# A change to a kernel

A Trainium2 kernel in raw Bass. Each change is traced through the code before it is run; then its result is given, and at the end why.

## The inputs

From the reference program:

~~~python
kernel_name = 'mk_gnn_preln_d4_gnn_r16_1c521f'
~~~

The reference program's inputs, by name, type and shape:

~~~text
x: float32 [3125, 256]
src: int32 [103125]
dst: int32 [103125]
edge_attr_18: float32 [103125, 18]
edge_attr_64: float32 [103125, 64]
edge_type_8: int32 [103125]
edge_weight: float32 [103125]
L0_gnn_Wqkv: float32 [256, 512]
L0_gnn_bqkv: float32 [512]
L0_gnn_Wk_rpe: float32 [18, 128]
L0_gnn_bk_rpe: float32 [128]
L0_gnn_Wq_rpe: float32 [18, 128]
L0_gnn_bq_rpe: float32 [128]
L1_gnn_Wq: float32 [256, 256]
L1_gnn_bq: float32 [256]
L1_gnn_Wk: float32 [256, 256]
L1_gnn_bk: float32 [256]
L1_gnn_Wv: float32 [256, 256]
L1_gnn_bv: float32 [256]
L1_gnn_We: float32 [64, 32]
L1_gnn_be: float32 [32]
L1_gnn_Wo: float32 [256, 256]
L1_gnn_bo: float32 [256]
L1_gnn_ln1_g: float32 [256]
L1_gnn_ln1_b: float32 [256]
L1_gnn_ln2_g: float32 [256]
L1_gnn_ln2_b: float32 [256]
L1_gnn_W1: float32 [256, 1024]
L1_gnn_b1: float32 [1024]
L1_gnn_W2: float32 [1024, 256]
L1_gnn_b2: float32 [256]
L1_gnn_alpha: float32 [1]
L1_gnn_beta: float32 [1]
L2_gnn_weight: float32 [8, 256, 256]
L2_gnn_gamma: float32 [256]
L2_gnn_beta: float32 [256]
L3_gnn_W: float32 [256, 256]
L3_gnn_attn_l: float32 [4, 64]
L3_gnn_attn_r: float32 [4, 64]
L3_gnn_bias: float32 [256]
~~~

## The kernel

This version passes the check below. Parts that the changes do not touch are left out, as marked.

~~~python
from contextlib import ExitStack, contextmanager
import concourse.bass as bass
from concourse import mybir
F32 = mybir.dt.float32
BF16 = mybir.dt.bfloat16
I32 = mybir.dt.int32
ALU = mybir.AluOpType
ACT = mybir.ActivationFunctionType
AX_X = mybir.AxisListType.X
P = 128
N, DIM, E = 3125, 256, 103125
NB = -(-N // P)
NR = NB * P
LAST = N - (NB - 1) * P
G = 8
T = 816
STEPS = T // G
EP = T * P
TB = -(-T // P)
TLAST = T - (TB - 1) * P
MAIN = 800
REST = E - MAIN * P
# ... lines 23 to 27 left out
ONE, SEG, KEY, IDX, IDX_REL, WEIGHT = range(6)
# ... lines 29 to 34 left out
        self.q_width, self.kv_width, self.koff = q_width, kv_width, koff
        self.out_width = DIM + 2 * heads
        self.msg_width = DIM + heads
@contextmanager
def phase(nc, label):
    sems = []
    with ExitStack() as ctx:
        class Ph:
            @staticmethod
            def sbuf(name, shape, dt=F32):
                return ctx.enter_context(nc.sbuf_tensor(f"{label}_{name}", shape, dt))
            @staticmethod
            def sem(name):
                s = nc.alloc_semaphore(f"{label}_{name}")
                sems.append(s)
                return s
            @staticmethod
            def block():
                return nc.Block()
        yield Ph
        nc.clear_and_free_semaphores(sems)
        nc.all_engine_barrier()
def bc(ap, n):
    return ap.unsqueeze(len(ap.shape)).to_broadcast([*ap.shape, n])
def repeated(eng, count):
    yield 0
    with eng.Fori(1, count) as step:
        yield step
def build_constants(nc, C):
    with phase(nc, "const") as ph:
        pool_step = ph.sem("pool_step")
        with ph.block() as block:
            @block.gpsimd
            def _(pool):
                n = [0]
                def link(ins):
                    n[0] += 1
                    ins.then_inc(pool_step, 1)
                    pool.wait_ge(pool_step, n[0])
                for ident in (C.ident, C.ident_b):
                    link(pool.memset(ident[:], 0.0))
                    link(pool.affine_select(out=ident[:], in_=ident[:], compare_op=ALU.not_equal, fill=1.0,
                                            base=0, pattern=[[-1, P]], channel_multiplier=1))
                for tri, sign in ((C.lower, 1), (C.upper, -1)):
                    link(pool.memset(tri[:], 1.0))
                    link(pool.affine_select(out=tri[:], in_=tri[:], compare_op=ALU.is_gt, fill=0.0,
                                            base=0, pattern=[[-sign, P]], channel_multiplier=sign))
                link(pool.memset(C.ones[:], 1.0))
                link(pool.memset(C.zeros[:], 0.0))
                link(pool.memset(C.zeros_b[:], 0.0))
                link(pool.iota(C.iota_i[:], pattern=[[1, P]], base=0, channel_multiplier=0))
                link(pool.tensor_copy(C.iota[:], C.iota_i[:]))
                link(pool.tensor_copy(C.iota_b[:], C.iota[:]))
def sort_edges(nc, C, O, label, key_dram, other_dram, attr_dram, type_dram, weight_dram):
    A, W = O.attrs, O.width
    rel = type_dram is not None
    ps = C.psum
    with phase(nc, label) as ph:
        key_i = ph.sbuf("key_i", [P, T], I32)
        idx_i = ph.sbuf("idx_i", [P, T], I32)
        hi_i = ph.sbuf("hi_i", [P, T], I32)
        lo_i = ph.sbuf("lo_i", [P, T], I32)
        hi_b = ph.sbuf("hi_b", [P, T], BF16)
        lo_b = ph.sbuf("lo_b", [P, T], BF16)
        seg_f = ph.sbuf("seg_f", [P, T])
        if rel:
            type_i = ph.sbuf("type_i", [P, T], I32)
            rel_i = ph.sbuf("rel_i", [P, T], I32)
            weight = ph.sbuf("weight", [P, T])
        hot_hi = ph.sbuf("hot_hi", [P, 2, G, NB], BF16)
        hot_lo = ph.sbuf("hot_lo", [P, 2, G, P], BF16)
        hot_hi_t = ph.sbuf("hot_hi_t", [NB, 2, G, P])
        hist = ph.sbuf("hist", [NB, P])
        cum = ph.sbuf("cum", [NB, P])
        before_row = ph.sbuf("before_row", [NB, 1])
        starts = ph.sbuf("starts", [NB, P])
        table = ph.sbuf("table", [NB, 2, P])
        junk = ph.sbuf("junk", [P, 2, G, P], BF16)
        base = ph.sbuf("base", [P, 2, G])
        rank = ph.sbuf("rank", [P, 2, G])
# ... lines 115 to 120 stand in the diff
        loaded = ph.sem("loaded")
        dve_step = ph.sem("dve_step")
        split = ph.sem("split")
        hist_ready = ph.sem("hist_ready")
        hist_used = [ph.sem(f"hist_used{b}") for b in range(2)]
        sums = ph.sem("sums")
        starts_ready = ph.sem("starts_ready")
        with ph.block() as block:
            loads = [(key_i, key_dram), (idx_i, other_dram)]
            if rel:
                loads += [(type_i, type_dram), (weight, weight_dram)]
            @block.gpsimd
            def _(pool):
                pool.memset(key_i[:], N).then_inc(filled, 1)
                pool.memset(idx_i[:], N).then_inc(filled, 1)
                if rel:
                    pool.memset(type_i[:], 0).then_inc(filled, 1)
                    pool.memset(weight[:], 0.0).then_inc(filled, 1)
                pool.memset(rec[:], 0.0).then_inc(filled, 1)
                pool.memset(seg_prev[:], 0.0).then_inc(filled, 1)
                pool.memset(seg_head[:], 0.0).then_inc(filled, 1)
            @block.sync
            def _(sp):
                sp.wait_ge(filled, len(loads) + 3)
                for tile, dram in loads:
                    sp.dma_start(tile[:, 0:MAIN], dram[0:MAIN * P].rearrange("(p j) -> p j", j=MAIN)).then_inc(loaded, 16)
                    rest = dram[MAIN * P:MAIN * P + RCOL * P].rearrange("(g p o) -> g p o", p=P, o=1)
                    for g in range(RCOL):
                        sp.dma_start(tile[:, MAIN + g:MAIN + g + 1], rest[g]).then_inc(loaded, 16)
                    sp.dma_start(tile[0:RLAST, MAIN + RCOL:MAIN + RCOL + 1],
                                 dram[E - RLAST:E].rearrange("(p o) -> p o", o=1)).then_inc(loaded, 16)
            @block.vector
            def _(dve):
                n = [0]
                def link(ins):
                    n[0] += 1
                    ins.then_inc(dve_step, 1)
                    dve.wait_ge(dve_step, n[0])
                dve.wait_ge(loaded, 16 * len(loads) * (RCOL + 2))
                link(dve.tensor_scalar(hi_i[:], key_i[:], 7, None, ALU.arith_shift_right))
                link(dve.tensor_scalar(lo_i[:], key_i[:], P - 1, None, ALU.bitwise_and))
                link(dve.tensor_copy(hi_b[:], hi_i[:]))
                link(dve.tensor_copy(lo_b[:], lo_i[:]))
                link(dve.tensor_scalar(seg_f[:], key_i[:], 1.0, None, ALU.add))
                if rel:
                    link(dve.scalar_tensor_tensor(out=rel_i[:], in0=idx_i[:], scalar=8.0, in1=type_i[:],
                                                  op0=ALU.mult, op1=ALU.add))
                dve.memset(rec[:, :, :, A + ONE:A + ONE + 1], 1.0)
        with ph.block() as block:
            @block.vector
            def _(dve):
                for j in repeated(dve, STEPS // 2):
                    for b in range(2):
                        dve.wait_ge(hist_used[b], j)
                        cols = bass.ds(j * (2 * G) + b * G, G)
                        dve.tensor_tensor(hot_hi[:, b], C.iota_b[:, 0:NB].unsqueeze(1).to_broadcast([P, G, NB]),
                                          bc(hi_b[:, cols], NB), ALU.is_equal).then_inc(hist_ready, 1)
                        dve.tensor_tensor(hot_lo[:, b], C.iota_b[:].unsqueeze(1).to_broadcast([P, G, P]),
                                          bc(lo_b[:, cols], P), ALU.is_equal).then_inc(hist_ready, 1)
                dve.wait_ge(sums, 1)
                dve.tensor_copy(hist[:], ps[0:NB, 0, 0:P]).then_inc(dve_step, 1)
                done = 6 + rel
                dve.wait_ge(dve_step, done)
                dve.tensor_tensor_scan(cum[:], C.ones[0:NB, :], hist[:], 0.0, ALU.mult, ALU.add).then_inc(starts_ready, 1)
                dve.wait_ge(sums, 2)
                dve.tensor_copy(before_row[:], ps[0:NB, 1, 0:1]).then_inc(dve_step, 1)
                dve.wait_ge(dve_step, done + 1)
                dve.scalar_tensor_tensor(out=starts[:], in0=cum[:], scalar=before_row[:], in1=hist[:],
                                         op0=ALU.add, op1=ALU.subtract).then_inc(starts_ready, 1)
                dve.wait_ge(sums, 3)
                dve.tensor_scalar(O.home_i[:], ps[:, 2, 0:NB], float(EP - 1), None, ALU.min)
                dve.tensor_scalar(O.has_edges[:], ps[:, 2, P:P + NB], 0.0, None, ALU.is_gt)
            @block.tensor
            def _(pe):
                pe.matmul(ps[0:NB, 0, 0:P], C.zeros_b[:, 0:NB], C.zeros_b[:], start=True, stop=False,
                          skip_group_check=True)
                for j in repeated(pe, STEPS // 2):
                    for b in range(2):
                        pe.wait_ge(hist_ready, j * 4 + 2 * b + 2)
                        for c in range(G):
                            last = pe.matmul(ps[0:NB, 0, 0:P], hot_hi[:, b, c, :], hot_lo[:, b, c, :],
                                             start=False, stop=False, skip_group_check=True)
                        last.then_inc(hist_used[b], 1)
                pe.matmul(ps[0:NB, 0, 0:P], C.zeros_b[:, 0:NB], C.zeros_b[:], start=False, stop=True,
                          skip_group_check=True).then_inc(sums, 1)
                pe.wait_ge(starts_ready, 1)
                pe.matmul(ps[0:NB, 1, 0:1], C.upper[0:NB, 0:NB], cum[:, P - 1:P], start=True, stop=True).then_inc(sums, 1)
                pe.wait_ge(starts_ready, 2)
# ... lines 209 to 220 stand in the diff
        table_moved = ph.sem("table_moved")
# ... lines 222 to 236 stand in the diff
                    sp.wait_ge(scattered[b], j * P)
                    if not tail:
                        sp.dma_start(rec[:, b, :, 0:A], attr_main[:, bass.ds(j * (2 * G) + b * G, G), :]).then_inc(attrs_in[b], 16)
                    elif b == 0:
                        sp.dma_start(rec[:, b, 0:RCOL, 0:A],
                                     attr_dram[MAIN * P:MAIN * P + RCOL * P, :].rearrange("(g p) a -> p g a", p=P)).then_inc(attrs_in[b], 16)
                        sp.dma_start(rec[0:RLAST, b, RCOL, 0:A], attr_dram[E - RLAST:E, :]).then_inc(attrs_in[b], 16)
                steps(sp, body)
            @block.gpsimd
            def _(pool):
                def body(j, b, tail):
                    pool.wait_ge(words_ready, j * 2 + b + 1)
                    pool.wait_ge(attrs_in[b], (j + (2 if tail and b == 0 else 0 if tail else 1)) * 16)
                    pool.wait_ge(pos_ready, j * 2 + b + 1)
                    pool.sem_inc(scatters_begun, 1)
                    for c in range(G):
                        pool.indirect_dma_start(O.rec, bass.IndirectOffsetOnAxis(ap=pos_i[:, b, c:c + 1], axis=0),
                                                rec[:, b, c, :], None).then_inc(scattered[b], 16)
                steps(pool, body)
                for b in range(2):
                    pool.wait_ge(scattered[b], (STEPS // 2) * P)
# ... lines 258 to 340 stand in the diff
        with ph.block() as block:
            seg_word = O.rec.rearrange("(t q) w -> q t w", q=P)[:, :, A + SEG]
            @block.sync
            def _(sp):
                with nc.allow_non_contiguous_dma(reason="one word per tile"):
                    for t0, tile, q, lag in ((0, seg_head, 0, 0), (0, seg_prev, P - 1, 1)):
                        for k in range(TB):
                            first, last = max(k * P - lag, 0), min((k + 1) * P, T) - lag
                            p0 = lag if k == 0 else 0
                            sp.dma_start(tile[p0:p0 + last - first, k:k + 1],
                                         seg_word[q, first:last].rearrange("(t o) -> t o", o=1)).then_inc(head_in, 16)
            @block.vector
            def _(dve):
                dve.wait_ge(head_in, 16 * 2 * TB)
                dve.tensor_tensor(seg_prev[:], seg_prev[:], seg_head[:], ALU.is_equal).then_inc(cont_step, 1)
                dve.wait_ge(cont_step, 1)
                dve.tensor_tensor(O.cont_key[:], seg_prev[:], seg_head[:], ALU.mult).then_inc(cont_step, 1)
                dve.wait_ge(cont_rows, 1)
                dve.tensor_copy(O.cont_row[:, 0:512], ps[0:16, 0, :]).then_inc(cont_step, 1)
                dve.tensor_copy(O.cont_row[:, 512:TB * P], ps[0:16, 1, 0:TB * P - 512]).then_inc(cont_step, 1)
                dve.memset(O.cont_pen[:], -BIG).then_inc(cont_step, 1)
                dve.wait_ge(cont_step, 5)
                dve.tensor_tensor(O.cont_pen[:, 1:TB * P], O.cont_row[:, 1:TB * P], O.cont_row[:, 0:TB * P - 1],
                                  ALU.not_equal).then_inc(cont_step, 1)
                dve.wait_ge(cont_step, 6)
                dve.tensor_scalar(O.cont_pen[:, 1:TB * P], O.cont_pen[:, 1:TB * P], -BIG, None, ALU.mult)
            @block.tensor
            def _(pe):
                pe.wait_ge(cont_step, 2)
                for k in range(TB):
                    last = pe.matmul(ps[0:16, k // 4, P * (k % 4):P * (k % 4) + P],
                                     O.cont_key[:, k:k + 1].to_broadcast([P, 16]), C.ident[:], start=True, stop=True)
                last.then_inc(cont_rows, 1)
class Consts:
    pass
def make_constants(nc, ctx):
    def sb(name, shape, dt=F32):
        return ctx.enter_context(nc.sbuf_tensor(name, shape, dt))
    C = Consts()
    C.psum = ctx.enter_context(nc.psum_tensor("banks", [P, 8, 512], F32))
    C.ident, C.ident_b = sb("ident", [P, P]), sb("ident_b", [P, P], BF16)
    C.lower, C.upper = sb("lower", [P, P]), sb("upper", [P, P])
    C.ones, C.zeros = sb("ones", [P, P]), sb("zeros", [P, P])
    C.zeros_b = sb("zeros_b", [P, P], BF16)
    C.iota, C.iota_i, C.iota_b = sb("iota", [P, P]), sb("iota_i", [P, P], I32), sb("iota_b", [P, P], BF16)
    return C
def make_order(nc, ctx, label, attrs, width):
    def sb(name, shape, dt=F32):
        return ctx.enter_context(nc.sbuf_tensor(f"{label}_{name}", shape, dt))
    O = Order(attrs, width)
    O.rec = nc.dram_tensor(f"{label}_records", (EP, width), F32, kind="Internal").ap()
    O.home_i, O.has_edges = sb("home", [P, NB], I32), sb("has_edges", [P, NB])
    O.cont_key, O.cont_row, O.cont_pen = sb("cont_key", [P, TB]), sb("cont_row", [16, TB * P]), sb("cont_pen", [16, TB * P + 1])
    return O
def edge_layer(nc, C, L, label, tabs, weights):
    kind, H, O, koff = L.kind, L.heads, L.order, L.koff
    W, MW, ps = O.width, L.msg_width, C.psum
    attr_layer = kind in (0, 1)
    word0 = 0 if attr_layer else O.attrs
    RW = W - word0
    seg, key, idx = (O.attrs - word0 + w for w in (SEG, KEY, IDX_REL if kind == 2 else IDX))
    K = O.attrs + 1
    KW = {0: DIM, 1: DIM // L.heads if H else 0}.get(kind, 0)
    HG = G * H
    dh = DIM // H if H else 0
    gathers = 1 if kind == 2 else 2
    with phase(nc, label) as ph:
        rec = ph.sbuf("rec", [P, 2, G, RW])
        reci = rec[:].bitcast(I32)
        kv = ph.sbuf("kv", [P, 2, G, koff + MW])
        q = ph.sbuf("q", [P, 2, G, L.q_width]) if L.q_width else None
        same = ph.sbuf("same", [P, 2, G, P])
        outs = ph.sbuf("outs", [P, 2, G, L.out_width])
        if attr_layer:
            w_attr = ph.sbuf("w_attr", [K, KW])
            attr_t = ph.sbuf("attr_t", [K, G, P])
            prod = ph.sbuf("prod", [P, G, L.q_width])
        if H:
            score = ph.sbuf("score", [P, G, H])
            seg_wide = ph.sbuf("seg_wide", [P, G, H])
# ... lines 421 to 460 left out
        def at(j, b):
            return lambda k, o: j * (2 * k) + (b * k + o)
        with ph.block() as block:
            @block.sync
            def _(sp):
# ... lines 466 to 472 left out
                records = O.rec.rearrange("(t p) w -> p t w", p=P)
                for j in repeated(sp, STEPS // 2):
                    for b in range(2):
                        sp.wait_ge(summed[b], j * G)
                        sp.dma_start(rec[:, b], records[:, bass.ds(j * (2 * G) + b * G, G), word0:W]).then_inc(rec_in[b], 16)
            @block.gpsimd
            def _(pool):
                for j in repeated(pool, STEPS // 2):
                    for b in range(2):
                        pool.wait_ge(rec_in[b], j * 16 + 16)
                        pool.sem_inc(gathers_begun, 1)
                        for c in range(G):
                            pool.indirect_dma_start(kv[:, b, c, 0:L.kv_width], None, tabs[0],
                                                    bass.IndirectOffsetOnAxis(ap=reci[:, b, c, idx:idx + 1], axis=0)
                                                    ).then_inc(gathered[b][c // 4], 16)
                            if gathers == 2:
                                pool.indirect_dma_start(q[:, b, c, :], None, tabs[1],
                                                        bass.IndirectOffsetOnAxis(ap=reci[:, b, c, key:key + 1], axis=0)
                                                        ).then_inc(gathered[b][c // 4], 16)
            @block.tensor
            def _(pe):
                if attr_layer:
                    pe.wait_ge(weights_in, 32 * len(weights))
                for j in repeated(pe, STEPS // 2):
                    for b in range(2):
                        n = at(j, b)
                        pe.wait_ge(rec_in[b], j * 16 + 16)
                        for h in range(2):
                            pe.wait_ge(same_done[h], n(1, 0))
                            for c in range(4):
                                last = pe.matmul(ps[:, 3 + 2 * h, P * c:P * c + P],
                                                 rec[:, b, 4 * h + c, seg:seg + 1].to_broadcast([P, P]), C.ident[:],
                                                 start=True, stop=True)
                            last.then_inc(same_keys, 1)
                        if H:
                            pe.wait_ge(max_copied, n(1, 0))
                            pe.wait_ge(seg_wide_done, n(1, 1))
                            pe.matmul(ps[0:HG, 4, 0:P], seg_wide[:].rearrange("p g h -> p (g h)"), C.ident[:],
                                      start=True, stop=True).then_inc(seg_turned, 1)
                        for h in range(2 if attr_layer else 0):
                            pe.wait_ge(attr_copied, n(2, h))
                            for c in range(4):
                                last = pe.transpose(ps[0:K, 0, P * c:P * c + P], rec[:, b, 4 * h + c, 0:K], C.ident[:])
# ... lines 516 to 530 left out
                        if H:
                            pe.wait_ge(score_done, n(1, 1))
                            pe.sem_inc(turns_begun, 1)
                            pe.transpose(ps[0:HG, 4, P:2 * P], score[:].rearrange("p g h -> p (g h)"), C.ident[:]).then_inc(score_turned, 1)
                            pe.wait_ge(exp_done, n(1, 1))
                            pe.sem_inc(turns_begun, 1)
                            pe.transpose(ps[:, 4, 2 * P:2 * P + HG], expo[:], C.ident[0:HG, 0:HG])
                            pe.transpose(ps[:, 4, 3 * P:3 * P + HG], seg_max[:], C.ident[0:HG, 0:HG]).then_inc(exp_turned, 1)
# ... lines 539 to 549 left out
            def _(dve):
# ... lines 551 to 554 left out
                for j in repeated(dve, STEPS // 2):
                    for b in range(2):
                        n = at(j, b)
# ... lines 558 to 562 left out
                        if H:
                            dve.wait_ge(rec_in[b], j * 16 + 16)
                            dve.tensor_copy(seg_wide[:], rec[:, b, :, seg:seg + 1].to_broadcast([P, G, H])).then_inc(seg_wide_done, 1)
                        dve.wait_ge(summed[b], j * G)
                        for h in range(2):
                            dve.wait_ge(same_keys, n(2, h + 1))
                            dve.tensor_tensor(same[:, b, 4 * h:4 * h + 4, :], ps[:, 3 + 2 * h, :].rearrange("p (c e) -> p c e", c=4),
                                              rec[:, b, 4 * h:4 * h + 4, seg:seg + 1].to_broadcast([P, 4, P]),
# ... lines 571 to 586 left out
                        if kind == 1:
                            dve.wait_ge(attr_mult, n(1, 1))
                            for h in range(2):
# ... lines 590 to 593 left out
                                ins = dve.tensor_tensor(k4, e4.unsqueeze(2).to_broadcast([P, 4, H, KW]), k4, ALU.add)
                                link(ins)
                            dve.sem_inc(attr_used[0], 1)
                        if attr_layer:
# ... lines 598 to 602 left out
                            else:
                                link(ins)
                                wt = rec[:, b, :, O.attrs + WEIGHT:O.attrs + WEIGHT + 1].to_broadcast([P, G, H])
# ... lines 606 to 628 left out
            def _(act):
                rows = C.sums[:, 0:L.out_width].rearrange("(t p) w -> p t w", p=P)
                for j in repeated(act, STEPS // 2):
                    for b in range(2):
                        n = at(j, b)
                        for h in range(2 if attr_layer else 0):
                            act.wait_ge(attr_turned, n(2, h + 1))
                            act.wait_ge(attr_mult, n(MULTS, 0))
                            act.copy(attr_t[:, 4 * h:4 * h + 4, :], ps[0:K, 0, :].rearrange("k (c e) -> k c e", c=4)).then_inc(attr_copied, 1)
# ... lines 638 to 644 left out
                        if H:
                            act.wait_ge(msg_done, n(2, 2))
                            act.copy(outs[:, b, :, MW:MW + H], ps[:, 4, 3 * P:3 * P + HG].rearrange("p (g h) -> p g h", g=G)).then_inc(max_copied, 1)
                        for c in range(G):
                            act.wait_ge(summed[b], j * G + c + 1)
                            act.copy(outs[:, b, c, 0:MW], ps[:, 6 + c % 2, 0:MW]).then_inc(out_free[c % 2], 1)
# ... lines 651 to 654 left out
                        act.dma_start(rows[:, bass.ds(j * (2 * G) + b * G, G), :], outs[:, b]).then_inc(stored[b], 16)
                for b in range(2):
                    act.wait_ge(stored[b], STEPS // 2 * 16)
def combine(nc, C, L, label, target, add):
    H, O, MW, ps = L.heads, L.order, L.msg_width, C.psum
# ... lines 660 to 662 left out
    with phase(nc, label) as ph:
# ... lines 664 to 687 left out
        with ph.block() as block:
# ... lines 689 to 699 left out
            def _(pe):
# ... lines 701 to 703 left out
                for k in range(TB):
                    last = pe.transpose(ps[0:H, k // 4, P * (k % 4):P * (k % 4) + P], conts[:, k, MW:MW + H], C.ident[:])
                last.then_inc(max_turned, 1)
                pe.wait_ge(row_ready, 1)
                for k in range(TB):
                    last = pe.transpose(ps[:, 2, H * k:H * k + H], max_row[:, P * k:P * k + P], C.ident[0:H, 0:H])
# ... lines 710 to 716 left out
            def _(dve):
# ... lines 718 to 732 left out
                turned = ps[:, 2, 0:TB * H].rearrange("p (k h) -> p k h", k=TB)
                dve.tensor_tensor(below[:], conts[:, :, MW:MW + H], turned, ALU.subtract).then_inc(conts_scaled, 1)
                dve.wait_ge(conts_scaled, 1)
                link(dve.tensor_copy(conts[:, :, MW:MW + H], turned))
# ... lines 737 to 750 left out
        with ph.block() as block:
            @block.gpsimd
            def _(pool):
                for b in repeated(pool, NB):
                    pool.wait_ge(merged, b)
                    pool.sem_inc(gathers_begun, 1)
                    pool.tensor_copy(home_at[:], O.home_i[:, bass.ds(b, 1)]).then_inc(home_at_set, 1)
                    pool.wait_ge(home_at_set, b + 1)
                    pool.sem_inc(gathers_begun, 1)
                    pool.indirect_dma_start(home[:], None, C.sums, bass.IndirectOffsetOnAxis(ap=home_at[:], axis=0)
# ... lines 761 to 776 left out
            def _(dve):
                links = (11 if add else 10) if H else 1
                def merge(b):
# ... lines 780 to 785 left out
                    dve.tensor_tensor(pick[:], node_id[:].unsqueeze(1).to_broadcast([P, TB, P]), bc(O.cont_key[:], P),
# ... lines 787 to 792 left out
                    has = O.has_edges[:, bass.ds(b, 1)]
                    into = target[:, bass.ds(b, 1), :].rearrange("p o w -> p (o w)")
# ... lines 795 to 827 left out
def layer_norm(nc, C, label, src, dst, affine=None, relu=True):
    with phase(nc, label) as ph:
# ... lines 830 to 836 left out
        with ph.block() as block:
            @block.sync
            def _(sp):
                if affine is not None:
                    for i, v in enumerate(affine):
                        sp.dma_start(gb[:, i, :], v.rearrange("(o n) -> o n", o=1).to_broadcast([P, DIM])).then_inc(vectors_in, 16)
# ... lines 843 to 847 left out
            def _(dve):
# ... lines 849 to 862 left out
                if affine is not None:
                    dve.wait_ge(vectors_in, 32)
                    link(dve.tensor_tensor(dst[:], dst[:], gb[:, 0, :].unsqueeze(1).to_broadcast([P, NB, DIM]), ALU.mult))
                    link(dve.tensor_tensor(dst[:], dst[:], gb[:, 1, :].unsqueeze(1).to_broadcast([P, NB, DIM]), ALU.add))
                if relu:
                    dve.tensor_scalar(dst[:], dst[:], 0.0, None, ALU.max)
def project(nc, C, label, src, parts, scales, stores, scores=None):
    ps = C.psum
    total = sum(w.shape[1] for w, _ in parts)
    banks = [(c, min(c + 512, total)) for c in range(0, total, 512)]
    CH = len(banks)
    with phase(nc, label) as ph:
# ... lines 875 to 886 left out
        turned = ph.sem("turned")
        turned_copied = ph.sem("turned_copied")
# ... lines 889 to 895 left out
        with ph.block() as block:
# ... lines 897 to 900 left out
            def _(sp):
                sp.wait_ge(bias_zero, 1)
                at = 0
                for w, vec in parts:
                    cols = slice(at, at + w.shape[1])
# ... lines 906 to 908 left out
                    at += w.shape[1]
                if scores is not None:
                    for i in range(2):
                        sp.dma_start(att[:, i, :], scores[0][i].rearrange("h d -> (h d)").rearrange("(o n) -> o n", o=1)
                                     .to_broadcast([P, DIM])).then_inc(weights_in, 16)
                for b in repeated(sp, NB):
# ... lines 915 to 917 left out
                    for dst, src_ap in stores(bass.ds(b * P, P), stage, att_sum if scores is not None else None):
# ... lines 919 to 921 left out
            def _(dve):
                if scores is not None:
                    dve.wait_ge(weights_in, 16 * n_loads)
                for b in repeated(dve, NB):
                    dve.wait_ge(turned, b)
                    dve.tensor_scalar(cur[:], src[:, bass.ds(b, 1), :].rearrange("p o w -> p (o w)"), 1.0, None,
                                      ALU.mult).then_inc(cur_ready, 1)
                    if scores is not None:
                        dve.wait_ge(staged, b * evacs + evacs)
                        dve.wait_ge(stored, b * (outs * 16))
                        dve.tensor_tensor(att_prod[:], stage[:].unsqueeze(1).to_broadcast([P, 2, DIM]), att[:], ALU.mult).then_inc(scored, 1)
# ... lines 933 to 936 left out
            def _(pe):
                pe.wait_ge(weights_in, 16 * n_loads)
                for b in repeated(pe, NB):
                    pe.wait_ge(cur_ready, b + 1)
                    pe.wait_ge(turned_copied, b)
                    for k in range(2):
                        last = pe.transpose(ps[:, 0, P * k:P * k + P], cur[:, P * k:P * k + P], C.ident[:])
                    last.then_inc(turned, 1)
                    pe.wait_ge(turned_copied, b + 1)
# ... lines 946 to 952 left out
            def _(act):
                for b in repeated(act, NB):
                    act.wait_ge(turned, b + 1)
                    act.wait_ge(mult_done, b * CH)
                    act.copy(cur_t[:], ps[:, 0, 0:2 * P].rearrange("p (k e) -> p k e", k=2)).then_inc(turned_copied, 1)
# ... lines 958 to 963 left out
def output_projection(nc, C, label, src, into, w_dram, b_dram, alpha_dram):
    ps = C.psum
    with phase(nc, label) as ph:
# ... lines 967 to 973 left out
        turned = ph.sem("turned")
        turned_copied = ph.sem("turned_copied")
        mult_done = ph.sem("mult_done")
        added = ph.sem("added")
        with ph.block() as block:
            @block.sync
            def _(sp):
                sp.dma_start(weight[:], w_dram.rearrange("(k p) n -> p k n", p=P)).then_inc(weights_in, 16)
                sp.dma_start(bias[:], b_dram.rearrange("(o n) -> o n", o=1)).then_inc(weights_in, 16)
                sp.dma_start(alpha[:], alpha_dram.rearrange("(o n) -> o n", o=1).to_broadcast([P, 1])).then_inc(weights_in, 16)
            @block.vector
            def _(dve):
                dve.wait_ge(weights_in, 48)
                for b in repeated(dve, NB):
                    blk = bass.ds(b, 1)
                    dve.wait_ge(turned, b)
# ... lines 990 to 994 left out
            def _(pe):
                pe.wait_ge(weights_in, 48)
                for b in repeated(pe, NB):
                    pe.wait_ge(cur_ready, b + 1)
                    pe.wait_ge(turned_copied, b)
                    for k in range(2):
                        last = pe.transpose(ps[:, 0, P * k:P * k + P], cur[:, P * k:P * k + P], C.ident[:])
                    last.then_inc(turned, 1)
                    pe.wait_ge(turned_copied, b + 1)
# ... lines 1004 to 1009 left out
            def _(act):
                for b in repeated(act, NB):
                    act.wait_ge(turned, b + 1)
                    act.wait_ge(mult_done, b)
                    act.copy(cur_t[:], ps[:, 0, 0:2 * P].rearrange("p (k e) -> p k e", k=2)).then_inc(turned_copied, 1)
def feed_forward(nc, C, label, src, y, x, w1, b1, w2, b2, beta_dram):
    ps = C.psum
    FF = w1.shape[1]
    FB = FF // P
    with phase(nc, label) as ph:
# ... lines 1020 to 1030 left out
        turned = ph.sem("turned")
        turned_copied = ph.sem("turned_copied")
# ... lines 1033 to 1036 left out
        with ph.block() as block:
            @block.sync
            def _(sp):
# ... lines 1040 to 1045 left out
                sp.dma_start(beta[:], beta_dram.rearrange("(o n) -> o n", o=1).to_broadcast([P, 1])).then_inc(weights_in, 16)
            loads = 16 * (4 + FB)
            @block.vector
            def _(dve):
                dve.wait_ge(weights_in, loads)
                for b in repeated(dve, NB):
                    blk = bass.ds(b, 1)
                    flat = lambda t: t[:, blk, :].rearrange("p o w -> p (o w)")
                    dve.wait_ge(turned, b)
# ... lines 1055 to 1061 left out
            def _(pe):
                pe.wait_ge(weights_in, loads)
                for b in repeated(pe, NB):
                    pe.wait_ge(cur_ready, b + 1)
                    for k in range(2):
                        last = pe.transpose(ps[:, 0, P * k:P * k + P], cur[:, P * k:P * k + P], C.ident[:])
                    last.then_inc(turned, 1)
                    pe.wait_ge(turned_copied, b + 1)
# ... lines 1070 to 1084 left out
            def _(act):
                act.wait_ge(weights_in, loads)
                for b in repeated(act, NB):
                    act.wait_ge(turned, b + 1)
                    act.copy(cur_t[:], ps[:, 0, 0:2 * P].rearrange("p (k e) -> p k e", k=2)).then_inc(turned_copied, 1)
# ... lines 1090 to 1095 left out
def batch_norm(nc, C, label, agg, x, gamma_dram, beta_dram):
    ps = C.psum
    with phase(nc, label) as ph:
# ... lines 1099 to 1110 left out
        with ph.block() as block:
# ... lines 1112 to 1118 left out
            def _(sp):
                for i, v in enumerate((gamma_dram, beta_dram)):
                    sp.dma_start(vecs[:, i, :], v.rearrange("(o n) -> o n", o=1).to_broadcast([P, DIM])).then_inc(vecs_in, 16)
# ... lines 1122 to 1133 left out
            def _(dve):
# ... lines 1135 to 1140 left out
                wide = lambda t: t.unsqueeze(1).to_broadcast([P, NB, DIM])
# ... lines 1142 to 1171 left out
def store_out(nc, C, x, bias_dram, out):
    with phase(nc, "store_out") as ph:
        bias = ph.sbuf("bias", [P, DIM])
        bias_in, added, stored = ph.sem("bias_in"), ph.sem("added"), ph.sem("stored")
        with ph.block() as block:
            @block.vector
            def _(dve):
                dve.wait_ge(bias_in, 16)
                dve.tensor_tensor(x[:], x[:], bias[:].unsqueeze(1).to_broadcast([P, NB, DIM]), ALU.add).then_inc(added, 1)
            @block.sync
            def _(sp):
                full = (NB - 1) * P
                sp.dma_start(bias[:], bias_dram.rearrange("(o n) -> o n", o=1).to_broadcast([P, DIM])).then_inc(bias_in, 16)
# ... lines 1185 to 1188 left out
def build(nc, A, out):
    with ExitStack() as ctx:
        C = make_constants(nc, ctx)
# ... lines 1192 to 1194 left out
        def table(name, rows, cols):
            return nc.dram_tensor(name, (rows, cols), F32, kind="Internal").ap()
        build_constants(nc, C)
        load_x(nc, C, A["x"], x)
        sort_edges(nc, C, by_src, "sort_src", A["src"], A["dst"], A["edge_attr_18"], None, None)
        sort_edges(nc, C, by_dst, "sort_dst", A["dst"], A["src"], A["edge_attr_64"], A["edge_type_8"], A["edge_weight"])
        H0 = 16
        q0, kv0 = table("q0", NR, P), table("kv0", NR, P + DIM)
        w = A["L0_gnn_Wqkv"]
        with nc.sbuf_tensor("h0", [P, NB, DIM], F32) as h:
            layer_norm(nc, C, "norm0", x, h)
            project(nc, C, "tables0", h, [(w, A["L0_gnn_bqkv"])],
# ... lines 1207 to 1209 left out
        C.sums = table("sums0", EP, L.out_width)
        edge_layer(nc, C, L, "edges0", (kv0, q0),
                   [(A["L0_gnn_Wk_rpe"], A["L0_gnn_bk_rpe"]), (A["L0_gnn_Wq_rpe"], A["L0_gnn_bq_rpe"])])
        combine(nc, C, L, "combine0", x, True)
        H1 = 8
        q1, kv1 = table("q1", NR, DIM), table("kv1", NR, 2 * DIM)
        with nc.sbuf_tensor("h1", [P, NB, DIM], F32) as h:
            layer_norm(nc, C, "norm1", x, h)
            with nc.sbuf_tensor("hn1", [P, NB, DIM], F32) as hn:
                layer_norm(nc, C, "norm1a", h, hn, (A["L1_gnn_ln1_g"], A["L1_gnn_ln1_b"]), relu=False)
                project(nc, C, "tables1", hn, [(A[f"L1_gnn_W{c}"], A[f"L1_gnn_b{c}"]) for c in "qkv"],
# ... lines 1221 to 1223 left out
            C.sums = table("sums1", EP, L.out_width)
            edge_layer(nc, C, L, "edges1", (kv1, q1), [(A["L1_gnn_We"], A["L1_gnn_be"])])
            with nc.sbuf_tensor("att1", [P, NB, DIM], F32) as att:
                combine(nc, C, L, "combine1", att, False)
                output_projection(nc, C, "out_proj1", att, h, A["L1_gnn_Wo"], A["L1_gnn_bo"], A["L1_gnn_alpha"])
                layer_norm(nc, C, "norm1b", h, att, (A["L1_gnn_ln2_g"], A["L1_gnn_ln2_b"]), relu=False)
                feed_forward(nc, C, "ff1", att, h, x, A["L1_gnn_W1"], A["L1_gnn_b1"], A["L1_gnn_W2"], A["L1_gnn_b2"],
                             A["L1_gnn_beta"])
        R = A["L2_gnn_weight"].shape[0]
        rel = table("rel2", NR * R, DIM)
        with nc.sbuf_tensor("h2", [P, NB, DIM], F32) as h:
            layer_norm(nc, C, "norm2", x, h)
            wide_rel = rel.rearrange("(n r) w -> n (r w)", r=R)
            project(nc, C, "tables2", h, [(A["L2_gnn_weight"][r], None) for r in range(R)],
# ... lines 1238 to 1240 left out
        C.sums = table("sums2", EP, L.out_width)
        edge_layer(nc, C, L, "edges2", (rel,), [])
        with nc.sbuf_tensor("agg2", [P, NB, DIM], F32) as agg:
            combine(nc, C, L, "combine2", agg, False)
            batch_norm(nc, C, "batch_norm2", agg, x, A["L2_gnn_gamma"], A["L2_gnn_beta"])
        H3 = A["L3_gnn_attn_l"].shape[0]
        feat, right = table("feat3", NR, H3 + DIM), table("right3", NR, H3)
        with nc.sbuf_tensor("h3", [P, NB, DIM], F32) as h:
            layer_norm(nc, C, "norm3", x, h)
            project(nc, C, "tables3", h, [(A["L3_gnn_W"], None)], [(0, DIM, 1.0)],
                    lambda rows, stage, sums: [(feat[rows, H3:], stage[:]), (feat[rows, 0:H3], sums[:, 0, :]), (right[rows, :], sums[:, 1, :])],
                    scores=((A["L3_gnn_attn_l"], A["L3_gnn_attn_r"]), H3))
        L = Layer(3, H3, by_dst, H3, H3 + DIM, H3)
        C.sums = table("sums3", EP, L.out_width)
        edge_layer(nc, C, L, "edges3", (feat, right), [])
        combine(nc, C, L, "combine3", x, True)
        store_out(nc, C, x, A["L3_gnn_bias"], out)
# ... lines 1258 to 1278 left out
~~~

## The check

Each version is built for the chip and then run in the instruction-level simulator with its race detector on. The run must end, and the outputs must be finite and agree with the reference within bounds. A version can fail by a data race, a semaphore race, a deadlock, NaN or inf, wrong values, a read of memory that it has not written, or a refusal by the build. The simulator fills memory that was never written with NaN and refuses most reads of bytes that still belong to an earlier tile. The race detector takes semaphore waits and drains, with what follows from them, as order. Queue order serves between TensorE's matmuls and transposes, except in the row-tile case below; on another engine it does not order a compute instruction's write after an earlier compute instruction's read, whatever the distance. It also counts as data races, when nothing orders them, two engines on one PSUM bank and 32-partition quadrant, reads included; two matmuls from different row tiles of one tiling mode into one bank and quadrant; and two Pool instructions in which different Q7 cores both read or both write the same 16 partitions, the cores being counted from each operand's start partition. A wait on an engine's compute instruction covers its earlier compute instructions. Most reads of SBUF or PSUM bytes last written under another tensor's name are refused, padding included.

## Change 1, to the kernel above

~~~diff
--- before.py
+++ after.py
@@ -115,6 +115,7 @@
         pos_i = ph.sbuf("pos_i", [P, 2, G], I32)
         rec = ph.sbuf("rec", [P, 2, G, W])
         reci = rec[:].bitcast(I32)
+        seg_cur = ph.sbuf("seg_cur", [P, 2, G])
         seg_prev = ph.sbuf("seg_prev", [P, TB])
         seg_head = ph.sbuf("seg_head", [P, TB])
         filled = ph.sem("filled")
@@ -209,12 +210,13 @@
                 pe.transpose(ps[:, 2, 0:NB], starts[:], C.ident[0:NB, 0:NB])
                 pe.transpose(ps[:, 2, P:P + NB], hist[:], C.ident[0:NB, 0:NB]).then_inc(sums, 1)
         hot_ready = ph.sem("hot_ready")
+        seg_ready = ph.sem("seg_ready")
         words_ready = ph.sem("words_ready")
         attrs_in = [ph.sem(f"attrs_in{b}") for b in range(2)]
         turned = ph.sem("turned")
         turned_copied = ph.sem("turned_copied")
         keys_ready = ph.sem("keys_ready")
-        ranked = [ph.sem(f"ranked{h}") for h in range(2)]
+        ranked = ph.sem("ranked")
         table_ready = ph.sem("table_ready")
         looked_up = ph.sem("looked_up")
         row_used = [ph.sem(f"row_used{b}") for b in range(2)]
@@ -222,15 +224,24 @@
         pos_ready = ph.sem("pos_ready")
         scattered = [ph.sem(f"scattered{b}") for b in range(2)]
         scatters_begun = ph.sem("scatters_begun")
-        static = ph.sem("static")
+        words_begun = ph.sem("words_begun")
         with ph.block() as block:
             attr_main = attr_dram[0:MAIN * P, :].rearrange("(p j) a -> p j a", j=MAIN)
-            def steps(eng, body):
+            def at(j, b):
+                return lambda k, o: j * (2 * k) + (b * k + o)
+            def steps(eng, body, head=None):
+                if head:
+                    head(0, 0)
                 for j in repeated(eng, MAIN // G // 2):
                     for b in range(2):
+                        if head:
+                            head(j + b, 1 - b)
                         body(j, b, False)
-                for b in range(2):
-                    body(MAIN // G // 2, b, True)
+                j = MAIN // G // 2
+                if head:
+                    head(j, 1)
+                body(j, 0, True)
+                body(j, 1, True)
             @block.sync
             def _(sp):
                 def body(j, b, tail):
@@ -258,83 +269,91 @@
             @block.scalar
             def _(act):
                 act.copy(table[:, 0, :], starts[:]).then_inc(table_ready, 1)
+                def head(j, b):
+                    n = at(j, b)
+                    if not (b == 0 and isinstance(j, int) and j == 0):
+                        act.wait_ge(pos_ready, n(1, 0) - 1)
+                    act.copy(seg_cur[:, b, :], seg_f[:, bass.ds(j * (2 * G) + b * G, G)]).then_inc(seg_ready, 1)
+                    for h in range(2):
+                        act.wait_ge(turned, n(2, h + 1))
+                        act.copy(hot_hi_t[:, b, 4 * h:4 * h + 4, :], ps[0:NB, h, :].rearrange("k (c e) -> k c e", c=4)).then_inc(turned_copied, 1)
                 def body(j, b, tail):
-                    n = lambda k, o: j * (2 * k) + (b * k + o)
+                    n = at(j, b)
                     cols = bass.ds(j * (2 * G) + b * G, G)
+                    for c in range(G):
+                        act.wait_ge(table_moved, n(G, c + 1))
+                        act.copy(table[:, (c + 1) % 2, :], ps[0:NB, 6, 0:P]).then_inc(table_ready, 1)
                     words = [(SEG, seg_f, rec), (KEY, key_i, reci), (IDX, idx_i, reci)]
                     if rel:
                         words += [(IDX_REL, rel_i, reci), (WEIGHT, weight, rec)]
                     act.wait_ge(scattered[b], j * P)
-                    act.wait_ge(static, 1)
+                    act.sem_inc(words_begun, 1)
                     for w, src, dst in words:
                         last = act.copy(dst[:, b, :, A + w], src[:, cols])
                     last.then_inc(words_ready, 1)
-                    for h in range(2):
-                        act.wait_ge(turned, n(2, h + 1))
-                        act.copy(hot_hi_t[:, b, 4 * h:4 * h + 4, :], ps[0:NB, h, :].rearrange("k (c e) -> k c e", c=4)).then_inc(turned_copied, 1)
-                    for c in range(G):
-                        act.wait_ge(table_moved, n(G, c + 1))
-                        act.copy(table[:, (c + 1) % 2, :], ps[0:NB, 6, 0:P]).then_inc(table_ready, 1)
-                steps(act, body)
+                steps(act, body, head)
             @block.vector
             def _(dve):
-                dve.memset(junk[:], 0.0).then_inc(static, 1)
-                def body(j, b, tail):
-                    n = lambda k, o: j * (2 * k) + (b * k + o)
+                def head(j, b):
+                    n = at(j, b)
                     cols = bass.ds(j * (2 * G) + b * G, G)
-                    dve.wait_ge(scattered[b], j * P)
+                    if not (b == 0 and isinstance(j, int) and j == 0):
+                        dve.wait_ge(table_moved, n(G, 0) - G)
                     dve.tensor_tensor(hot_hi[:, b], C.iota_b[:, 0:NB].unsqueeze(1).to_broadcast([P, G, NB]),
                                       bc(hi_b[:, cols], NB), ALU.is_equal).then_inc(hot_ready, 1)
                     dve.tensor_tensor(hot_lo[:, b], C.iota_b[:].unsqueeze(1).to_broadcast([P, G, P]),
                                       bc(lo_b[:, cols], P), ALU.is_equal).then_inc(hot_ready, 1)
+                def body(j, b, tail):
+                    n = at(j, b)
                     for h in range(2):
                         dve.wait_ge(keys_ready, n(2, h + 1))
                         for c in range(4 * h, 4 * h + 4):
                             last = dve.scalar_tensor_tensor(out=junk[:, 0, c], in0=ps[:, 4 + h, P * (c % 4):P * (c % 4) + P],
-                                                            scalar=rec[:, b, c, A + SEG:A + SEG + 1], in1=C.lower[:],
+                                                            scalar=seg_cur[:, b, c:c + 1], in1=C.lower[:],
                                                             op0=ALU.is_equal, op1=ALU.mult, accum_out=rank[:, b, c:c + 1])
-                        last.then_inc(ranked[h], 1)
-                    dve.wait_ge(hot_ready, n(2, 2))
+                        last.then_inc(ranked, 1)
                     for c in range(G):
                         dve.wait_ge(looked_up, n(G, c + 1))
                         last = dve.scalar_tensor_tensor(out=junk[:, 1, c], in0=ps[:, 2 + c % 2, 0:P], scalar=1.0,
                                                         in1=hot_lo[:, b, c, :], op0=ALU.mult, op1=ALU.mult,
                                                         accum_out=base[:, b, c:c + 1])
                         last.then_inc(row_used[c % 2], 1)
+                    dve.wait_ge(ranked, n(2, 2))
                     for h in range(2):
-                        dve.wait_ge(ranked[h], j * 2 + b + 1)
                         dve.wait_ge(row_used[h], n(4, 4))
+                    dve.wait_ge(scattered[b], j * P)
                     dve.tensor_tensor(pos_i[:, b, :], base[:, b, :], rank[:, b, :], ALU.add).then_inc(pos_ready, 1)
-                steps(dve, body)
+                steps(dve, body, head)
             @block.tensor
             def _(pe):
                 pe.matmul(ps[0:NB, 6, 0:P], C.ident[0:NB, 0:NB], starts[:], start=True, stop=False, skip_group_check=True)
-                def body(j, b, tail):
-                    n = lambda k, o: j * (2 * k) + (b * k + o)
+                def head(j, b):
+                    n = at(j, b)
                     pe.wait_ge(hot_ready, n(2, 2))
+                    pe.wait_ge(turned_copied, n(2, 0))
                     for h in range(2):
                         for c in range(4):
                             last = pe.matmul(ps[0:NB, h, P * c:P * c + P], hot_hi[:, b, 4 * h + c, :], C.ident_b[:],
                                              start=True, stop=True)
                         last.then_inc(turned, 1)
-                    pe.wait_ge(words_ready, j * 2 + b + 1)
+                    pe.wait_ge(seg_ready, n(1, 1))
+                    pe.wait_ge(ranked, n(2, 0))
                     for h in range(2):
-                        pe.wait_ge(ranked[h], j * 2 + b)
                         for c in range(4):
-                            last = pe.matmul(ps[:, 4 + h, P * c:P * c + P],
-                                             rec[:, b, 4 * h + c, A + SEG:A + SEG + 1].to_broadcast([P, P]), C.ident[:],
-                                             start=True, stop=True)
+                            last = pe.matmul(ps[:, 4 + h, P * c:P * c + P], seg_cur[:, b, 4 * h + c:4 * h + c + 1].to_broadcast([P, P]),
+                                             C.ident[:], start=True, stop=True)
                         last.then_inc(keys_ready, 1)
+                def body(j, b, tail):
+                    n = at(j, b)
+                    pe.wait_ge(turned_copied, n(2, 2))
                     for c in range(G):
-                        if c % 4 == 0:
-                            pe.wait_ge(turned_copied, n(2, c // 4 + 1))
                         pe.wait_ge(table_ready, n(G, c + 1))
+                        pe.matmul(ps[0:NB, 6, 0:P], hot_hi[:, b, c, :], hot_lo[:, b, c, :],
+                                  start=False, stop=False, skip_group_check=True).then_inc(table_moved, 1)
                         pe.wait_ge(row_used[c % 2], n(4, c // 2))
                         pe.matmul(ps[:, 2 + c % 2, 0:P], hot_hi_t[:, b, c, :], table[:, c % 2, :],
                                   start=True, stop=True).then_inc(looked_up, 1)
-                        pe.matmul(ps[0:NB, 6, 0:P], hot_hi[:, b, c, :], hot_lo[:, b, c, :],
-                                  start=False, stop=False, skip_group_check=True).then_inc(table_moved, 1)
-                steps(pe, body)
+                steps(pe, body, head)
         head_in = ph.sem("head_in")
         cont_step = ph.sem("cont_step")
         cont_rows = ph.sem("cont_rows")
~~~

### Trace

1. The diff, hunk by hunk.
 - Setup: adds SBUF `seg_cur` [P,2,G] F32 (64 bytes per partition).
 - Semaphores: adds `seg_ready` and `words_begun`, merges `ranked[0..1]` into one `ranked`, and drops `static`.
 - `steps`: gains a `head`, run one step ahead of `body`; `at(j, b)` replaces the local lambdas.
 - ACT: `head` writes `seg_cur` and `hot_hi_t`; `body` writes `table`, then the words of `rec`.
 - DVE: `head` writes `hot_hi`/`hot_lo`; `body` reads banks 4, 5, 2, 3 and writes `junk`, `rank`, `base`, `pos_i`. The memset of `junk` goes.
 - PE: `head` writes banks 0, 1, 4, 5; `body` writes banks 6, 2, 3, with the table update now ahead of the lookup.

2. Step order. MAIN//G//2 = 50 and STEPS = 102. Before the loop comes head(0,0). In the loop, b=0 runs head(j,1) then body(j,0), and b=1 runs head(j+1,0) then body(j,1). At j=49 the last head is head(50,0). After the loop come head(50,1), body(50,0), body(50,1). With global step s=2j+b, heads run 0..101 once each, and body s always follows head s+1. The order is H0 H1 B0 H2 B1 … H101 B100 B101. `repeated` yields 0 and then a register, so `j + b` is an int or an expression. The guard in `head` tests for int 0 and b 0, which is true only for the first head. The column slice for head(50,1) is 50*16+8 = 808..815, inside T = 816.

3. Counts. at(j,b)(k,o) = k*s+o. PE's head adds 2 to `turned` and 2 to `keys_ready`; ACT's head adds 2 to `turned_copied` and 1 to `seg_ready`; DVE's body adds 2 to `ranked`, 8 to `looked_up`'s consumers split 4 and 4 over `row_used`, and 1 to `pos_ready`. The constants agree with these: `turned` 2s+1, 2s+2; `keys_ready` 2s+1, 2s+2; `row_used[c%2]` 4s+c//2; `table_moved` 8s+c+1.

4. Can the one-ahead order deadlock? For s=0, DVE H0 writes the hots. PE H0 waits for `hot_ready` 2, does banks 0 and 1, then waits for `seg_ready` 1, which ACT H0 gives first. ACT then copies the turned keys. PE H1 waits for `hot_ready` 4; DVE H1 waits for `table_moved` n(8,0)-8 = 0 and passes. PE then needs `turned_copied` 2, given by ACT H0, then `seg_ready` 2 (ACT H1, `pos_ready` ≥ 0), then `ranked` ≥ 2. Those come from DVE B0, which needs `keys_ready` 1 and 2 from PE H0. PE's keys for step 1 wait on them, and DVE B0 then goes on to `looked_up` 1, which PE B0 gives after H1. No cycle there.
 For s=2: DVE H2 (after B0) waits `table_moved` ≥ 8, given in PE B0. ACT H2 waits `pos_ready` ≥ 1, which DVE B0 gives. PE H2 follows B0. ACT B0 waits for `table_moved` up to 8 and precedes ACT H2.

5. Is ACT B0's place before H2 a cycle through the scatters? `scattered[b]` ≥ 128j at ACT B(s) needs the scatter of s-2, which Pool issues after `words_ready` s-1 and `pos_ready` s-1, given by earlier bodies. DVE waits on `scattered` just before `pos_i`. That too asks only for step s-2. P = 128 = 8 scatters × 16, so 128j covers all the earlier scatters of slot b. The order closes without a loop.

6. PE body: the lookup of column c now follows the table update for c. It reads `table[:, c%2]` while the matmul has changed bank 6, and ACT writes `table[:, (c+1)%2]` from bank 6 after `table_moved` n+1. The lookup c therefore still reads the value before column c's update, from the other slot, so rows before c are counted. Before, the update came after the lookup, so `table_moved` c+1 also covered lookup c. Now the write of slot (c+1)%2 needs lookup c-1, the last reader of that slot, to be complete. PE issues lookup c-1, then update c, whose `table_moved` increment ACT waits on at c+1. A wait on an engine's compute instruction covers its earlier compute instructions, and the TensorE page states that MATMULs start and complete in program order, so lookup c-1 is covered. Across steps, update 0 of step s+1 comes after lookup 7 of step s on the same queue. Slot parity holds because G is even.

7. Does the bank 6 read by ACT race with PE's next update? Update c+1 waits `table_ready` n+c+2. The initial copy gives 1, and ACT's copy c gives c+2, so the read ends before the next write. The first update waits `table_ready` 1 while bank 6 holds the `starts` matmul, issued with start=True. Reading partial sums in the group is allowed by the Trainium skill's PSUM page, when synchronised.

8. `hot_hi`/`hot_lo` slot b rewrite by DVE head s. Readers of step s-2: PE head transposes, PE updates (`hot_hi`, `hot_lo`), and DVE's own base read of `hot_lo`. The wait is n(8,0)-8 = 8(s-1), that is all updates of steps 0..s-2, and PE's earlier transposes are covered. DVE's own read of `hot_lo[:, b]` in body s-2 is on the same engine, where queue order does not serve. H(s) follows B(s-2) on DVE. B(s-2) contains waits `row_used[h]` ≥ 4(s-2)+4, which are on the increments of every base instruction. Ordered.
 The visibility of `hot_lo[:, b]` to DVE's read in body s: the old `dve.wait_ge(hot_ready, n(2, 2))` is gone. DVE writes `hot_lo` in head s; body s reads it after `looked_up` n(8,1). That lookup follows PE head s's wait on `hot_ready` 2s+2, so the order comes through PE transitively.

9. `hot_hi_t` slot b, ACT head s: earlier readers are the lookups of s-2. ACT H(s) waits `pos_ready` ≥ s-1, meaning pos of step s-2 is done, and DVE's body s-2 waited on all its lookups. The same wait covers `seg_cur[:, b]`: PE key matmuls s-2 (via `keys_ready`) and DVE rank reads of s-2, waited through `ranked` 2(s-2)+2 before `pos_i`.

10. DVE's read of `seg_cur` needs ACT's write: `keys_ready` follows PE's `seg_ready` n(1,1) = s+1. Ordered. `seg_f` was written by DVE in the first block, linked and fenced by the block ends.

11. PSUM banks 0 and 1: PE head s waits `turned_copied` ≥ 2s, so both copies of s-1 are done. Banks 4 and 5: `ranked` ≥ 2s, with DVE's step s-1 reads complete. Is the single `ranked` ambiguous? All increments come from one engine in order, 2 per step. Banks 2 and 3: `row_used` 4s+c//2 covers the read of the previous column of that parity. The earlier block used bank 2 and ended at a block end.

12. `junk`: slot 0 is written by rank ops and slot 1 by base ops; column c is rewritten each step. The write-after-write on DVE is covered by the `ranked` and `row_used` waits at the end of each body. `rank[:, b]`, `base[:, b]` are read by the `pos_i` add of s-2. The next writer, body s, comes after DVE body s-1; is the add of s-2 finished? Rank ops in body s wait `keys_ready` 2s+1, which follows PE `seg_ready` s+1, which ACT gave after `pos_ready` ≥ s-1, covering that add. Closed for `rank`, and `base` comes later. `junk` is never read, so the removed memset is not needed for initialisation.

13. `pos_i[:, b]`: rewritten after `scattered[b]` ≥ 128j, so the offset reads are done. Words in `rec`: ACT waits the same, and then `words_ready`. The `static` wait had ordered only the `junk` memset. The loader's `attrs_in` and Pool lines are unchanged, and write disjoint columns.

14. Semaphore races. `words_begun` is incremented by ACT and never waited on; it mirrors `scatters_begun`. `scattered[b]` is awaited by SP, ACT and DVE at 128j; Pool's next scatters of slot b wait `words_ready`, `attrs_in` and `pos_ready`, which each follow those waits: ACT's `words_ready` from the copies, DVE's `pos_ready` after its own wait, SP's `attrs_in`. For the tail with b=1, SP issues no DMA but Pool's other waits still hold; SP's own wait at j=50 could lag Pool's increments. That printed pattern is SP's and untouched, and its values only rise from one issuer. For a DMA semaphore, SP at `scattered[1]` ≥ 6400 with step 101's increments in flight could be met differently; body(50,1) of Pool waits `attrs_in[1]` ≥ 50*16, already satisfied. The base order has the same freedom, but DVE's wait and ACT's wait on the same semaphore each require all 6400 before `pos_ready`/`words_ready` s+1, so every earlier increment is in before new ones begin. Closed.

15. Legality: the `seg_cur` broadcast [P,P] as stationary F32 matches the earlier `rec` use; the scalar operand is [P,1] F32; `bass.ds` with `j + b` expressions stays affine. `n(1, 0) - 1` for j=0, b=1 gives 0. In the loop, with j a register, head(j+1, 0) gives 2(j+1)-1, positive.

16. Weighed up: the riskiest new access is ACT's early overwrite of `table` after the update moved ahead of the lookup. In-order matmul completion and `table_moved` for the next column close it. Next is the same-engine reuse of `hot_lo`, closed through `row_used`. No fault stands, and the forecast is that the run ends with correct values.

Verdict before the run: it passes the check (chance of passing: 80 in 100).

### Result

The version passed the check.

## Why change 1 passed

A near version failed with a data race:

~~~text
PsumBankConflict: PSUM bank conflict (core 0): PE WRITE(banks) and the earlier Activation READ(banks) both use PSUM bank 0, partitions 0-31, and nothing orders them: the earlier instruction is Activation instruction #3 and engine PE is only synchronized with Activation instructions through #2.
Prior Instruction I-548 : ACT TensorCopy wait:S[sort_src_turned]>=1 out=[dt.float32@sort_src_hot_hi_t_set:[[2048, 25], [1, 512]]] in=[dt.float32@banks_set:[[4096, 25], [1, 512]]]  update:S[sort_src_turned_copied]++1
[cut]
~~~

From that version to this one:

~~~diff
--- before.py
+++ after.py
@@ -331,4 +331,5 @@
                     n = at(j, b)
                     pe.wait_ge(hot_ready, n(2, 2))
+                    pe.wait_ge(turned_copied, n(2, 0))
                     for h in range(2):
                         for c in range(4):
~~~

The place most easily broken is PSUM bank 0. Banks 0 and 1 have no second slot, yet PE now turns step s+1's keys in `head` before `body` s.

The near version lacks only `pe.wait_ge(turned_copied, n(2, 0))`. Its message names a PE write against Activation instruction #3, the `hot_hi_t` copy that waits `turned>=1`; PE is synchronized only through #2. By program order ACT #1 is the `table` copy, #2 the `seg_cur` copy (which PE saw through `seg_ready`), and #3 head 0's first copy. The PE writer is unnamed, likely head 1's first matmul into bank 0.

With the line, head 1 waits for `turned_copied` 2, both copies of head 0. For s of 2 or more, body s-2 on PE also waits `table_ready` 8(s-2)+2, which ACT gives after head s-1, so the exposed step is s=1. Before the change, `pe.wait_ge(turned_copied, n(2, c // 4 + 1))` in each step's lookups came before the next step's turns.

The deciding rule, in the check and the Trainium skill's PSUM page, is that two engines must be ordered per bank and 32-partition quadrant. The other risk, the `table` update ahead of the lookup, is closed by slot parity, `table_moved` and in-order matmuls. The near version was not run on a chip.

The trace in hindsight. The forecast was right. Step 11 decided it: "PE head s waits `turned_copied` ≥ 2s, so both copies of s-1 are done", which is the line the near version lacks. Step 11 did not show that only s=1 depends on it.

Step 2 has one false phrase: "body s always follows head s+1". This holds for s = 0 to 100; body 101 follows body 100, as there is no head 102, which step 2's own order shows.

The other counts recompute: `table_moved` 8(s-1), `pos_ready` s-1, `ranked` 2s, `scattered` 6400. The pass is consistent with steps 6, 8 and 14, whose doubts were the `table` slots, `hot_lo` reuse and the tail. Step 13 rested partly on the loader and Pool lines staying unchanged, which the diff shows. No step rested on left-out lines.

To carry over. When a producer is moved one step ahead of its consumer, list every buffer that has no second slot, here PSUM banks 0 and 1 and also banks 4 and 5, which `ranked` guards, and check the first look-ahead trip for a wait on the previous step's reader, since later trips may be covered by other waits.
